# Two-layer masked graph attention with residuals over 64 graphs

A Trainium2 kernel in Tile, and a series of changes to it. Each change is traced through the code, then its result is given.

The kernel takes two graphs per step for 32 steps, and an event list sorted by `(period * PERIOD + place, len(events))` fixes the order in which the steps' pieces are written. TensorE does projections, scores, transposes and weighted sums; VectorE and ScalarE evacuate PSUM, and together with GpSimd they mask, exponentiate, normalise and form block sums. Many products over blocks of two by two use seven block products in place of eight, with sums held in blocks 3 to 6 of `hT`, `oT0` and `oT1`. `tc.manual_schedule` keeps the written order on the four compute engines, dependency tracking places the semaphores, and pools with one to four slots per tag limit how far steps overlap. The fast path uses exponentials without a maximum, records `extremes`, and `general_path` recomputes everything if a limit is passed.

## The inputs

The reference program's inputs, by name, type and shape:

~~~text
x: float32 [64, 256, 512]
adj: bool [64, 256, 256]
L0_gnn_Wq: float32 [512, 256]
L0_gnn_Wk: float32 [512, 256]
L0_gnn_Wv: float32 [512, 256]
L0_gnn_Wo: float32 [256, 512]
L0_gnn_bo: float32 [512]
L1_gnn_gamma: float32 [512]
L1_gnn_beta: float32 [512]
L1_gnn_w_qkv: float32 [1536, 512]
L1_gnn_w_out: float32 [512, 512]
L1_gnn_b_out: float32 [512]
~~~

## The kernel

This version passes the check below.

~~~python
from contextlib import ExitStack
import concourse.bass as bass
import concourse.tile as tile
from concourse import mybir
from concourse.masks import make_identity
from concourse._compat import with_exitstack
FP = mybir.dt.float32
BF = mybir.dt.bfloat16
U8 = mybir.dt.uint8
I32 = mybir.dt.int32
AF = mybir.ActivationFunctionType
ALU = mybir.AluOpType
EPS = 1e-5
BIG = 1e30
SMAX = 3e38
LIMIT = 1e20
@with_exitstack
def general_path(
    ctx: ExitStack,
    tc: tile.TileContext,
    x: bass.AP,
    adj: bass.AP,
    wq: bass.AP,
    wk: bass.AP,
    wv: bass.AP,
    wo: bass.AP,
    bo: bass.AP,
    gamma: bass.AP,
    beta: bass.AP,
    w_qkv: bass.AP,
    w_out: bass.AP,
    b_out: bass.AP,
    out: bass.AP,
):
    nc = tc.nc
    P = 128
    B, N, D = x.shape
    DH = 64
    G = 2
    NIC = N // P
    NT = G * NIC
    T = G * N
    NC = D // P
    I0 = wq.shape[1]
    I1 = w_out.shape[1]
    PR0, PR1 = I0 // P, I1 // P
    SCALE = DH ** -0.5
    const = ctx.enter_context(tc.tile_pool(name="gconst", bufs=1))
    io = ctx.enter_context(tc.tile_pool(name="gio", bufs=1))
    act = ctx.enter_context(tc.tile_pool(name="gact", bufs=1))
    sm = ctx.enter_context(tc.tile_pool(name="gsm", bufs=2))
    stat = ctx.enter_context(tc.tile_pool(name="gstat", bufs=2))
    ps_sc = ctx.enter_context(tc.tile_pool(name="gps_sc", bufs=3, space=bass.MemoryType.PSUM))
    ps_pt = ctx.enter_context(tc.tile_pool(name="gps_pt", bufs=2, space=bass.MemoryType.PSUM))
    ps_mm = ctx.enter_context(tc.tile_pool(name="gps_mm", bufs=3, space=bass.MemoryType.PSUM))
    ident = const.tile([P, P], FP, name="ident")
    make_identity(nc, ident)
    offdiag = const.tile([P, NIC, N], FP, name="offdiag")
    nc.gpsimd.memset(offdiag, 1.0)
    for t in range(NIC):
        nc.gpsimd.tensor_scalar(
            offdiag[:, t, t * P:(t + 1) * P], ident, -1.0, 1.0, op0=ALU.mult, op1=ALU.add
        )
    mhalf = const.tile([P, NT], FP, name="mhalf")
    nc.gpsimd.memset(mhalf, -0.5)
    wqkv0 = const.tile([P, NC, 3, I0], FP, name="wqkv0")
    for k, w in enumerate((wq, wk, wv)):
        nc.scalar.dma_start(wqkv0[:, :, k, :], w.rearrange("(c p) o -> p c o", p=P))
    wo0 = const.tile([P, PR0, D], FP, name="wo0")
    nc.scalar.dma_start(wo0, wo.rearrange("(c p) o -> p c o", p=P))
    def row(v, name):
        t = const.tile([P, D], FP, name=name)
        nc.scalar.dma_start(t, bass.AP(tensor=v.tensor, offset=v.offset, ap=[[0, P], [1, D]]))
        return t
    bo_b = row(bo, "bo_b")
    bout_b = row(b_out, "bout_b")
    gb = const.tile([P, 2, NC], FP, name="gb")
    wqkv1 = const.tile([P, NC, 3 * I1], FP, name="wqkv1")
    wo1 = const.tile([P, PR1, D], FP, name="wo1")
    def late_weights():
        gbr = const.tile([2 * NC, P], FP, name="gbr")
        nc.scalar.dma_start(gbr[:NC], gamma.rearrange("(c p) -> c p", p=P))
        nc.scalar.dma_start(gbr[NC:], beta.rearrange("(c p) -> c p", p=P))
        pg = ps_mm.tile([P, 2, NC], FP, name="mm")
        nc.tensor.transpose(pg.rearrange("p a c -> p (a c)"), gbr, ident[:2 * NC, :2 * NC])
        nc.vector.tensor_copy(gb, pg)
        for src, dst in ((w_qkv, wqkv1), (w_out, wo1)):
            rows, nin = src.shape[0] // P, src.shape[1] // P
            for r0 in range(0, rows, 4):
                wr = act.tile([P, 4, src.shape[1]], FP, name="wr", tag=("h1", "oT1")[r0 // 4 % 2])
                nc.scalar.dma_start(wr, src[r0 * P:(r0 + 4) * P].rearrange("(r p) i -> p r i", p=P))
                for c in range(nin):
                    pw = ps_mm.tile([P, 4 * P], FP, name="mm")
                    for r in range(4):
                        nc.tensor.transpose(
                            pw[:, r * P:(r + 1) * P], wr[:, r, c * P:(c + 1) * P], ident
                        )
                    nc.vector.tensor_copy(dst[:, c, r0 * P:(r0 + 4) * P], pw)
    def moments(src, name):
        mv = stat.tile([P, NT, 2], FP, name=name)
        for t in range(NT):
            bs = stat.tile([P, 6], FP, name="bs")
            nc.vector.bn_stats(bs, src[:, t, :])
            nc.vector.bn_aggr(mv[:, t, :], bs)
        return mv
    def rsqrt(var, name):
        r = stat.tile([P, NT], FP, name=name)
        nc.gpsimd.tensor_tensor(r, var, mhalf, ALU.pow)
        return r
    def center_scale(dst, src, mv, r):
        for t in range(NT):
            nc.vector.tensor_scalar(
                dst[:, t, :], src[:, t, :], mv[:, t, 0:1], r[:, t:t + 1],
                op0=ALU.subtract, op1=ALU.mult,
            )
    def transposed(h, name, evacuate):
        hT = act.tile([P, NC, T], FP, name=name)
        for c in range(NC):
            ph = ps_mm.tile([P, T], FP, name="mm")
            for t in range(NT):
                nc.tensor.transpose(ph[:, t * P:(t + 1) * P], h[:, t, c * P:(c + 1) * P], ident)
            evacuate(hT[:, c, :], ph, c)
        return hT
    def project(hT, w, inner, lyr):
        pairs = inner // P
        qT = act.tile([P, pairs, T], FP, name=f"qT{lyr}")
        kT = act.tile([P, pairs, T], FP, name=f"kT{lyr}")
        v = act.tile([P, NT, inner], FP, name=f"v{lyr}")
        for pr in range(pairs):
            for k, dst in ((0, qT), (1, kT)):
                pp = ps_mm.tile([P, T], FP, name="mm")
                for c in range(NC):
                    nc.tensor.matmul(
                        pp, w(c, k)[:, pr * P:(pr + 1) * P], hT[:, c, :],
                        start=(c == 0), stop=(c == NC - 1),
                    )
                nc.scalar.copy(dst[:, pr, :], pp)
        for t in range(NT):
            pv = ps_mm.tile([P, T], FP, name="mm")
            for c in range(NC):
                nc.tensor.matmul(
                    pv[:, :inner], hT[:, c, t * P:(t + 1) * P], w(c, 2),
                    start=(c == 0), stop=(c == NC - 1),
                )
            nc.scalar.copy(v[:, t, :], pv[:, :inner])
        return qT, kT, v
    def probs(qT, kT, neg, g, pr):
        sc = [ps_sc.tile([P, NIC, N], FP, name="sc") for _ in range(2)]
        for ic in range(NIC):
            for e in range(2):
                rows = slice(e * DH, (e + 1) * DH)
                i0 = g * N + ic * P
                nc.tensor.matmul(
                    sc[e][:, ic, :], qT[rows, pr, i0:i0 + P], kT[rows, pr, g * N:(g + 1) * N],
                    start=True, stop=True,
                )
        pm = sm.tile([P, 2, NIC, N], FP, name="pm")
        st = stat.tile([P, 3, 2, NIC], FP, name="st")
        for e in range(2):
            for ic in range(NIC):
                nc.vector.tensor_tensor_reduce(
                    out=pm[:, e, ic, :], in0=sc[e][:, ic, :], in1=neg[:, g * NIC + ic, :],
                    scale=-SCALE, scalar=SMAX, op0=ALU.add, op1=ALU.min,
                    accum_out=st[:, 0, e, ic:ic + 1],
                )
                nc.scalar.activation(
                    pm[:, e, ic, :], pm[:, e, ic, :], AF.Exp,
                    bias=st[:, 0, e, ic:ic + 1], scale=-1.0,
                    accum_out=st[:, 1, e, ic:ic + 1],
                )
            nc.vector.reciprocal(st[:, 2, e, :], st[:, 1, e, :])
            for ic in range(NIC):
                nc.vector.tensor_scalar(
                    pm[:, e, ic, :], pm[:, e, ic, :], st[:, 2, e, ic:ic + 1], None, op0=ALU.mult
                )
        return pm
    def weigh(pm, v, oT, g, pr):
        pT = sm.tile([P, 2, NIC, N], FP, name="pT")
        for e in range(2):
            pp = ps_pt.tile([P, NIC, N], FP, name="pt")
            for jc in range(NIC):
                for ic in range(NIC):
                    nc.tensor.transpose(
                        pp[:, jc, ic * P:(ic + 1) * P], pm[:, e, ic, jc * P:(jc + 1) * P], ident
                    )
            nc.vector.tensor_copy(pT[:, e], pp)
        po = ps_mm.tile([P, T], FP, name="mm")
        for jc in range(NIC):
            for e in range(2):
                c0 = pr * P + e * DH
                nc.tensor.matmul(
                    po[e * DH:(e + 1) * DH, :N], v[:, g * NIC + jc, c0:c0 + DH], pT[:, e, jc, :],
                    start=(jc == 0), stop=(jc == NIC - 1),
                )
        nc.scalar.copy(oT[:, pr, g * N:(g + 1) * N], po[:, :N])
    def attend(qkv, neg, pairs, lyr):
        qT, kT, v = qkv
        oT = act.tile([P, pairs, T], FP, name=f"oT{lyr}")
        units = [(g, pr) for g in range(G) for pr in range(pairs)]
        pending = []
        for u in units:
            pending.append((probs(qT, kT, neg, *u), u))
            if len(pending) > 2:
                pm, w = pending.pop(0)
                weigh(pm, v, oT, *w)
        for pm, w in pending:
            weigh(pm, v, oT, *w)
        return oT
    def combine(oT, w, pairs, res):
        for t in range(NT):
            po = ps_mm.tile([P, T], FP, name="mm")
            for pr in range(pairs):
                nc.tensor.matmul(
                    po[:, :D], oT[:, pr, t * P:(t + 1) * P], w[:, pr, :],
                    start=(pr == 0), stop=(pr == pairs - 1),
                )
            nc.vector.tensor_tensor(res[:, t, :], po[:, :D], res[:, t, :], ALU.add)
    def prepare(xt, ad):
        n0 = io.tile([P, NT, N], FP, name="n0")
        nc.gpsimd.tensor_scalar(n0, ad, -1.0, BIG, op0=ALU.add, op1=ALU.mult)
        n1 = io.tile([P, NT, N], FP, name="n1")
        for g in range(G):
            nc.gpsimd.tensor_tensor(
                n1[:, g * NIC:(g + 1) * NIC, :], n0[:, g * NIC:(g + 1) * NIC, :], offdiag, ALU.mult
            )
        mv = moments(xt, "mv0")
        ve = stat.tile([P, NT], FP, name="ve0")
        nc.vector.tensor_scalar(ve, mv[:, :, 1], EPS, None, op0=ALU.add)
        h = act.tile([P, NT, D], FP, name="h0")
        center_scale(h, xt, mv, rsqrt(ve, "r0"))
        for t in range(NT):
            nc.gpsimd.tensor_tensor(xt[:, t, :], xt[:, t, :], bo_b, ALU.add)
        hT = transposed(
            h, "hT0", lambda d, p, c: nc.scalar.activation(d, p, AF.Relu)
        )
        qkv = project(hT, lambda c, k: wqkv0[:, c, k, :], I0, 0)
        return n0, n1, qkv
    def layer1_front(x1):
        mv = moments(x1, "mv1")
        ge = act.tile([P, NT, D], FP, name="h1")
        for t in range(NT):
            nc.vector.tensor_scalar(
                ge[:, t, :], x1[:, t, :], mv[:, t, 0:1], 0.0, op0=ALU.subtract, op1=ALU.max
            )
        mg = moments(ge, "mg")
        ve = stat.tile([P, NT], FP, name="ve1")
        nc.vector.tensor_scalar(ve, mv[:, :, 1], EPS, EPS, op0=ALU.add, op1=ALU.mult)
        nc.vector.tensor_tensor(ve, ve, mg[:, :, 1], ALU.add)
        center_scale(ge, ge, mg, rsqrt(ve, "r1"))
        for t in range(NT):
            nc.gpsimd.tensor_tensor(x1[:, t, :], x1[:, t, :], bout_b, ALU.add)
        return ge
    def layer1_project(ge):
        hT = transposed(
            ge, "hT1",
            lambda d, p, c: nc.vector.tensor_scalar(
                d, p, gb[:, 0, c:c + 1], gb[:, 1, c:c + 1], op0=ALU.mult, op1=ALU.add
            ),
        )
        return project(hT, lambda c, k: wqkv1[:, c, k * I1:(k + 1) * I1], I1, 1)
    late_weights()
    with tc.For_i(0, B, G) as first:
        graphs = bass.ds(first, G)
        xt = io.tile([P, NT, D], FP, name="xt")
        nc.sync.dma_start(xt, x[graphs].rearrange("g (t p) d -> p (g t) d", p=P))
        ad = io.tile([P, NT, N], U8, name="ad")
        nc.sync.dma_start(ad, adj[graphs].rearrange("g (t p) j -> p (g t) j", p=P))
        n0, n1, qkv0 = prepare(xt, ad)
        oT0 = attend(qkv0, n0, PR0, 0)
        combine(oT0, wo0, PR0, xt)
        qkv1 = layer1_project(layer1_front(xt))
        oT1 = attend(qkv1, n1, PR1, 1)
        combine(oT1, wo1, PR1, xt)
        nc.sync.dma_start(out[graphs].rearrange("g (t p) d -> p (g t) d", p=P), xt)
@with_exitstack
def fast_path(
    ctx: ExitStack,
    tc: tile.TileContext,
    x: bass.AP,
    adj: bass.AP,
    wq: bass.AP,
    wk: bass.AP,
    wv: bass.AP,
    wo: bass.AP,
    bo: bass.AP,
    gamma: bass.AP,
    beta: bass.AP,
    w_qkv: bass.AP,
    w_out: bass.AP,
    b_out: bass.AP,
    out: bass.AP,
    ident: bass.AP,
    extremes: bass.AP,
):
    nc = tc.nc
    P = 128
    B, N, D = x.shape
    DH = 64
    G = 2
    NSTEP = B // G
    NIC = N // P
    NT = G * NIC
    T = G * N
    NC = D // P
    I0 = wq.shape[1]
    I1 = w_out.shape[1]
    PR0, PR1 = I0 // P, I1 // P
    SCALE = DH ** -0.5
    const = ctx.enter_context(tc.tile_pool(name="const", bufs=1))
    io = ctx.enter_context(tc.tile_pool(name="io", bufs=2))
    act = ctx.enter_context(tc.tile_pool(name="act", bufs=1))
    sm = ctx.enter_context(tc.tile_pool(name="sm", bufs=2))
    stat = ctx.enter_context(tc.tile_pool(name="stat", bufs=4))
    dram = ctx.enter_context(tc.tile_pool(name="dram", bufs=2, space=bass.MemoryType.DRAM))
    ps_sc = ctx.enter_context(tc.tile_pool(name="ps_sc", bufs=4, space=bass.MemoryType.PSUM))
    ps_mm = ctx.enter_context(tc.tile_pool(name="ps_mm", bufs=1, space=bass.MemoryType.PSUM))
    ctx.enter_context(tc.manual_schedule(engines={mybir.EngineType.PE, mybir.EngineType.DVE, mybir.EngineType.Activation, mybir.EngineType.Pool}))
    banks, held = ["m0", "m1", "m2", "m3"], set()
    def mm_tile(shape, dt=FP, hold=False):
        tag = next(b for b in banks if b not in held)
        banks.remove(tag)
        banks.append(tag)
        if hold:
            held.add(tag)
        return ps_mm.tile(shape, dt, name="mm", tag=tag)
    identb = const.tile([P, P], BF, name="identb")
    nc.vector.tensor_copy(identb, ident)
    offdiag = const.tile([P, G, P], BF, name="offdiag")
    for g in range(G):
        nc.vector.tensor_scalar(offdiag[:, g, :], ident, -1.0, 1.0, op0=ALU.mult, op1=ALU.add)
    ones = const.tile([P, 32], FP, name="ones")
    nc.vector.memset(ones, 1.0)
    mhalf = const.tile([P, NT], FP, name="mhalf")
    nc.gpsimd.memset(mhalf, -0.5)
    NB = 7
    A_OF = {(0, 0): 0, (0, 1): 1, (1, 0): 2, (1, 1): 3}
    B_OF = ((0, 8, 7), (1, 3, 1))
    O_OF = ((0, 6, 5), (1, 3, 1))
    PRODUCT = {1: (0, 0), 2: (1, 1), 3: (6, 2), 4: (3, 6), 5: (2, 3), 6: (4, 4), 7: (5, 5)}
    def weight_sum(eng, w, i):
        n, a, b, op = (
            (5, 0, 2, ALU.subtract), (2, 2, 3, ALU.add), (4, 2, 0, ALU.subtract), (6, 1, 4, ALU.subtract),
        )[i]
        eng.tensor_tensor(w[:, n], w[:, a], w[:, b], op)
    def act_sums0(b, eng=nc.gpsimd):
        eng.tensor_tensor(b[:, 3], b[:, 7 if b.shape[1] > NB else 5], b[:, 0], ALU.subtract)
    def act_sums1(b, eng=nc.gpsimd):
        eng.tensor_tensor(b[:, 4], b[:, 2], b[:, 3], ALU.subtract)
        eng.tensor_tensor(b[:, 5], b[:, 2], b[:, 7 if b.shape[1] > NB else 5], ALU.subtract)
        eng.tensor_tensor(b[:, 6], b[:, 1], b[:, 4], ALU.subtract)
    H0, H1, HD = I0 // 2, I1 // 2, D // 2
    HC, HP0, HP1 = NC // 2, PR0 // 2, PR1 // 2
    wqk0 = const.tile([P, NB, HC, 2, H0], FP, name="wqk0")
    wv0 = const.tile([P, NC, I0], FP, name="wv0")
    wo0 = const.tile([P, NB, HP0, HD], FP, name="wo0")
    wqkv1 = const.tile([P, NB, HC, 3, H1], FP, name="wqkv1")
    wo1 = const.tile([P, NB, HP1, HD], FP, name="wo1")
    bo_b = const.tile([P, D], FP, name="bo_b")
    bout_b = const.tile([P, D], FP, name="bout_b")
    gb = const.tile([P, 2, NC], FP, name="gb")
    def first_weights():
        for i in range(2):
            for k, w in enumerate((wq, wk)):
                nc.sync.dma_start(
                    wqk0[:, 2 * i:2 * i + 2, :, k, :].rearrange("p j c o -> p (j c) o"),
                    w[:, i * H0:(i + 1) * H0].rearrange("(c p) o -> p c o", p=P),
                )
        nc.scalar.dma_start(wv0, wv.rearrange("(c p) o -> p c o", p=P))
        for i in range(2):
            nc.scalar.dma_start(
                wo0[:, 2 * i:2 * i + 2].rearrange("p j c o -> p (j c) o"),
                wo[:, i * HD:(i + 1) * HD].rearrange("(c p) o -> p c o", p=P),
            )
        for v, t in ((bo, bo_b), (b_out, bout_b)):
            nc.scalar.dma_start(t, bass.AP(tensor=v.tensor, offset=v.offset, ap=[[0, P], [1, D]]))
        gbr = sm.tile([2 * NC, P], FP, name="gbr", tag="inv", bufs=1)
        nc.scalar.dma_start(gbr[:NC], gamma.rearrange("(c p) -> c p", p=P))
        nc.scalar.dma_start(gbr[NC:], beta.rearrange("(c p) -> c p", p=P))
        return gbr
    def gamma_beta(gbr):
        pg = mm_tile([P, 2, NC])
        nc.tensor.transpose(pg.rearrange("p a c -> p (a c)"), gbr, ident[:2 * NC, :2 * NC])
        nc.vector.tensor_copy(gb, pg)
    def weight_loads():
        pair = act.tile([P, 2, 4, D], FP, name="wr", tag="oT1")
        blocks = [
            pair[:, 0], pair[:, 1],
            act.tile([P, 4, D], FP, name="wr", tag="v1"), io.tile([P, 4, D], FP, name="wr", tag="xt"),
        ]
        for n, wr in enumerate(blocks):
            src, r0 = (w_qkv, 4 * n) if n < 3 else (w_out, 0)
            nc.scalar.dma_start(wr, src[r0 * P:(r0 + 4) * P].rearrange("(r p) i -> p r i", p=P))
        return blocks
    def weight_block(wr, n, c):
        pw = mm_tile([P, 4 * P])
        for r in range(4):
            nc.tensor.transpose(pw[:, r * P:(r + 1) * P], wr[:, r, c * P:(c + 1) * P], ident)
        for i in range(2):
            blk = A_OF[i, c // HC]
            dst = wqkv1[:, blk, c % HC, n, :] if n < 3 else wo1[:, blk, c % HC, :]
            copy = nc.vector.tensor_copy if i == 0 and c % 2 == 0 else nc.scalar.copy
            copy(dst, pw[:, i * H1:(i + 1) * H1])
    S = [dict() for _ in range(NSTEP)]
    def load_h(s):
        h = act.tile([P, NT, D], FP, name="h")
        src = x[s * G:(s + 1) * G].rearrange("g (t p) d -> p (g t) d", p=P)
        if s == 0:
            for t in range(NT):
                nc.sync.dma_start(h[:, t, :], src[:, t, :])
        else:
            nc.sync.dma_start(h, src)
        ad = io.tile([P, NT, N], U8, name="ad", bufs=1)
        nc.sync.dma_start(ad, adj[s * G:(s + 1) * G].rearrange("g (t p) j -> p (g t) j", p=P))
        S[s].update(h=h, ad=ad)
    def load_x(s):
        xt = io.tile([P, NT, D], FP, name="xt")
        nc.sync.dma_start(xt, x[s * G:(s + 1) * G].rearrange("g (t p) d -> p (g t) d", p=P))
        S[s]["xt"] = xt
    def first_bias(s):
        xt = S[s]["xt"]
        for t in range(NT):
            nc.gpsimd.tensor_tensor(xt[:, t, :], xt[:, t, :], bo_b, ALU.add)
    def adjacency_cast(s):
        S[s]["adb"] = act.tile([P, NT, N], BF, name="adb", tag="ab")
        nc.gpsimd.tensor_copy(S[s]["adb"], S[s]["ad"])
    def neighbours(s, g):
        st = S[s]
        if g == 0:
            st["any"] = stat.tile([P, NT], BF, name="any_of", bufs=2)
        rows = slice(g * NIC, (g + 1) * NIC)
        nc.vector.tensor_reduce(
            st["any"][:, rows], st["ad"][:, rows], axis=mybir.AxisListType.X, op=ALU.max
        )
    def spread_neighbours(s):
        row = dram.tile([NT, P], BF, name="row")
        nc.sync.dma_start(row.rearrange("t p -> p t"), S[s]["any"])
        ne = S[s]["ne"] = act.tile([P, T], BF, name="ne")
        nc.sync.dma_start(ne, bass.AP(tensor=row.tensor, offset=row.offset, ap=[[0, P], [1, T]]))
    def adjacency_turn(s):
        adb = S[s]["adb"]
        pa = mm_tile([P, NIC, G, N], BF)
        for g in range(G):
            for kc in range(NIC):
                for ic in range(NIC):
                    nc.tensor.transpose(
                        pa[:, kc, g, ic * P:(ic + 1) * P],
                        adb[:, g * NIC + ic, kc * P:(kc + 1) * P], identb,
                    )
        S[s]["adT"] = act.tile([P, NIC, G, N], BF, name="adT", tag="ab")
        nc.scalar.copy(S[s]["adT"], pa)
    def masks(s):
        st = S[s]
        adT = st["adT"]
        n1 = st["n1"] = act.tile([P, NIC, G, N], BF, name="n1", bufs=3)
        n0 = st["n0"] = act.tile([P, NIC, G, N], BF, name="n0")
        nc.gpsimd.tensor_scalar(n1, adT, -1.0, BIG, op0=ALU.add, op1=ALU.mult)
        for kc in range(NIC):
            nc.gpsimd.tensor_tensor(
                n0[:, kc].rearrange("p g n -> p (g n)"),
                n1[:, kc].rearrange("p g n -> p (g n)"), st["ne"], ALU.mult,
            )
        for kc in range(NIC):
            v = n1[:, kc, :, kc * P:(kc + 1) * P]
            nc.gpsimd.tensor_tensor(v, v, offdiag, ALU.mult)
    def moments(mv, src, t):
        bs = stat.tile([P, 6], FP, name="bs", bufs=2)
        nc.vector.bn_stats(bs, src[:, t, :])
        nc.vector.bn_aggr(mv[:, t, 0:2], bs)
    def row_scales(s, var):
        st = S[s]
        st["r"] = stat.tile([P, NT], FP, name="r", bufs=2)
        st["mr"] = stat.tile([P, NT], FP, name="mr", bufs=2)
        nc.gpsimd.tensor_tensor(st["r"], var, mhalf, ALU.pow)
        nc.gpsimd.tensor_scalar(
            st["mr"], st["mean"][:, :, 0], -1.0, 0.0, op0=ALU.mult, op1=ALU.add
        )
        nc.gpsimd.tensor_tensor(st["mr"], st["mr"], st["r"], ALU.mult)
    def scale_row(s, t):
        h, r, mr = S[s]["h"], S[s]["r"][:, t:t + 1], S[s]["mr"][:, t:t + 1]
        if s == 0 and t % 2:
            nc.vector.tensor_scalar(h[:, t, :], h[:, t, :], r, mr, op0=ALU.mult, op1=ALU.add)
        else:
            nc.scalar.activation(h[:, t, :], h[:, t, :], AF.Identity, bias=mr, scale=r)
    def norm0(s, t):
        st = S[s]
        if t == 0:
            st["mean"] = stat.tile([P, NT, 2], FP, name="mv0", bufs=2)
        moments(st["mean"], st["h"], t)
        if t == NT - 1:
            ve = stat.tile([P, NT], FP, name="ve", bufs=2)
            nc.gpsimd.tensor_scalar(
                ve, st["mean"][:, :, 1], EPS, 1.0, op0=ALU.add, op1=ALU.mult
            )
            row_scales(s, ve)
    NORM1 = (2, 3, 0, 1)
    def norm1(s, k):
        st, x1, t = S[s], S[s]["xt"], NORM1[k]
        if k == 0:
            st["mv"] = stat.tile([P, NT, 3], FP, name="mv1", bufs=2)
            st["mean"] = stat.tile([P, NT, 2], FP, name="mg", bufs=2)
            st["h"] = act.tile([P, NT, D], FP, name="h")
        mv, h = st["mv"], st["h"]
        moments(mv, x1, t)
        nc.scalar.mul(mv[:, t, 2:3], mv[:, t, 0:1], -1.0)
        nc.scalar.activation(h[:, t, :], x1[:, t, :], AF.Relu, bias=mv[:, t, 2:3])
    def second_bias(s, t):
        x1 = S[s]["xt"]
        nc.gpsimd.tensor_tensor(x1[:, t, :], x1[:, t, :], bout_b, ALU.add)
    def norm1_rest(s, k):
        st, t = S[s], NORM1[k]
        mv, mg, h = st["mv"], st["mean"], st["h"]
        moments(mg, h, t)
        if k == NT - 1:
            ve = stat.tile([P, NT], FP, name="ve", bufs=2)
            nc.gpsimd.tensor_scalar(ve, mv[:, :, 1], EPS, EPS, op0=ALU.add, op1=ALU.mult)
            nc.gpsimd.tensor_tensor(ve, ve, mg[:, :, 1], ALU.add)
            row_scales(s, ve)
    def transpose_h(s, lyr, c):
        st = S[s]
        if c == 0:
            st["hT"] = act.tile([P, NB + 1, HC, N], FP, name="hT")
        ph = mm_tile([P, G, N])
        pv = ph.rearrange("p g n -> p (g n)")
        for t in range(NT):
            nc.tensor.transpose(pv[:, t * P:(t + 1) * P], st["h"][:, t, c * P:(c + 1) * P], ident)
        b0, b1, step = B_OF[c // HC]
        dst = st["hT"][:, b0:b1:step, c % HC, :]
        if lyr == 0:
            nc.scalar.activation(dst, ph, AF.Relu)
        else:
            nc.scalar.activation(
                dst, ph, AF.Identity, bias=gb[:, 1, c:c + 1], scale=gb[:, 0, c:c + 1]
            )
    def evacuate(n, bank, region):
        r11, r12, r21, r22 = region
        add = nc.vector.tensor_tensor
        if n == 1:
            nc.scalar.copy(r21, bank)
        elif n == 6:
            add(r21, bank, r21, ALU.add)
        elif n == 5:
            add(r22, bank, r21, ALU.add)
        elif n == 7:
            add(r22, bank, r22, ALU.add)
        elif n == 2:
            nc.scalar.copy(r11, bank)
        elif n == 3:
            add(r12, bank, r21, ALU.add)
        else:
            add(r21, bank, r21, ALU.add)
    def accumulate(n, bank, region, u, last):
        r11, r12, r21, r22 = region
        add = nc.vector.tensor_tensor
        if n == 1:
            nc.scalar.copy(u, bank)
        elif n == 6:
            add(u, bank, u, ALU.add)
        elif n in (5, 7):
            add(r22, bank, r22, ALU.add)
        elif n == 2:
            add(r11, bank, r11, ALU.add)
        elif n == 4:
            add(r21, bank, r21, ALU.add)
        else:
            add(r12, bank, r12, ALU.add)
        sums = SUM_U_LAST if last else SUM_U
        if n in sums:
            r = region[sums[n]]
            (nc.vector if last else nc.gpsimd).tensor_tensor(r, r, u, ALU.add)
    SUM_U = {7: 3, 3: 1, 4: 2}
    SUM_U_LAST = {6: 1, 7: 3, 4: 2}
    SHARED = {2: 1, 4: 7, 3: 5}
    def bank_of(st, key, n, width):
        if n not in SHARED:
            hold = n in SHARED.values()
            bank = mm_tile([P, 2, width], hold=hold)
            if hold:
                st[key, n] = bank, banks[-1]
            return bank, True
        bank, tag = st.pop((key, SHARED[n]))
        held.remove(tag)
        banks.remove(tag)
        banks.append(tag)
        return bank, False
    def project_qk(s, lyr, a, n):
        st = S[s]
        half, w = (PR0, PR1)[lyr] // 2, (wqk0, wqkv1)[lyr]
        if n == 1:
            for pr in (a, a + half):
                st["qk", lyr, pr] = sm.tile([P, 2, T], FP, name="qk", bufs=2)
        t0, t1 = st["qk", lyr, a], st["qk", lyr, a + half]
        bank, first = bank_of(st, ("qk", a), n, N)
        wa, ba = PRODUCT[n]
        for k in range(2):
            for c in range(HC):
                nc.tensor.matmul(
                    bank[:, k, :], w[:, wa, c, k, a * P:(a + 1) * P], st["hT"][:, ba, c, :],
                    start=first and (k, c) == (0, 0), stop=(k, c) == (1, HC - 1),
                    skip_group_check=True,
                )
        def rest():
            evacuate(n, bank, (t0[:, :, :N], t0[:, :, N:], t1[:, :, :N], t1[:, :, N:]))
            if lyr == 0 and n in (3, 4):
                t = t0 if n == 3 else t1
                nc.gpsimd.tensor_tensor(t[:, 0, :], t[:, 0, :], st["ne"], ALU.mult)
        return rest
    def token_rows(out_tile, width):
        return [
            out_tile[:, j * NIC:(j + 1) * NIC, i * width:(i + 1) * width]
            for i in range(2) for j in range(2)
        ]
    def project_v0(s, t):
        st = S[s]
        if t == 0:
            st["v0"] = act.tile([P, NT, I0], FP, name="v0")
        bank = mm_tile([P, I0])
        for c in range(NC):
            b0, _, step = B_OF[c // HC]
            i = t % NIC * P
            nc.tensor.matmul(
                bank, st["hT"][:, b0 + t // NIC * step, c % HC, i:i + P], wv0[:, c, :],
                start=(c == 0), stop=(c == NC - 1),
            )
        return lambda: nc.scalar.copy(st["v0"][:, t, :], bank)
    def project_v1(s, n):
        st = S[s]
        if n == 1:
            st["v1"] = act.tile([P, NT, I1], FP, name="v1")
        bank, first = bank_of(st, "v", n, H1)
        wa, ba = PRODUCT[n]
        for t in range(NIC):
            for c in range(HC):
                nc.tensor.matmul(
                    bank[:, t, :], st["hT"][:, ba, c, t * P:(t + 1) * P], wqkv1[:, wa, c, 2, :],
                    start=first and (t, c) == (0, 0), stop=(t, c) == (NIC - 1, HC - 1),
                    skip_group_check=True,
                )
        return lambda: evacuate(n, bank, token_rows(st["v1"], H1))
    def combine(s, lyr, n):
        st = S[s]
        if n == 1:
            st["u"] = sm.tile([P, NIC, HD], FP, name="u", bufs=1)
        oT, w, half = st[f"oT{lyr}"], (wo0, wo1)[lyr], (HP0, HP1)[lyr]
        bank, first = bank_of(st, "c", n, HD)
        wa, ba = PRODUCT[n]
        for t in range(NIC):
            for c in range(half):
                nc.tensor.matmul(
                    bank[:, t, :], oT[:, ba, c, t * P:(t + 1) * P], w[:, wa, c, :],
                    start=first and (t, c) == (0, 0), stop=(t, c) == (NIC - 1, half - 1),
                    skip_group_check=True,
                )
        last = (s, lyr) == (NSTEP - 1, 1)
        return lambda: accumulate(n, bank, token_rows(st["xt"], HD), st["u"], last)
    def store_block(s, i, j):
        rows, cols = slice(j * NIC, (j + 1) * NIC), slice(i * HD, (i + 1) * HD)
        nc.sync.dma_start(
            out[s * G + j, :, cols].rearrange("(t p) d -> p t d", p=P), S[s]["xt"][:, rows, cols]
        )
    def store(s):
        nc.sync.dma_start(
            out[s * G:(s + 1) * G].rearrange("g (t p) d -> p (g t) d", p=P), S[s]["xt"]
        )
    units = [0]
    def scores(s, lyr, pr):
        st = S[s]
        qk = st.pop(("qk", lyr, pr))
        sc = [[ps_sc.tile([P, NIC, N], FP, name="sc") for e in range(2)] for g in range(G)]
        for g in range(G):
            for kc in range(NIC):
                for e in range(2):
                    rows = slice(e * DH, (e + 1) * DH)
                    k0 = g * N + kc * P
                    nc.tensor.matmul(
                        sc[g][e][:, kc, :], qk[rows, 1, k0:k0 + P],
                        qk[rows, 0, g * N:(g + 1) * N], start=True, stop=True,
                    )
        p = [sm.tile([P, G, NIC, N], FP, name="p", bufs=4) for _ in range(2)]
        pd = sm.tile([P, 2, G, N], FP, name="pd", bufs=1)
        st["sc", lyr, pr], st["p", lyr, pr] = sc, (p, pd)
    def mask_scores(s, lyr, pr, g):
        st = S[s]
        sc, (p, pd), neg = st["sc", lyr, pr][g], st["p", lyr, pr], st[f"n{lyr}"]
        for e in range(2):
            nc.vector.tensor_tensor(p[e][:, g], sc[e], neg[:, :, g, :], ALU.add)
    def exponentials(s, lyr, pr, g):
        p, pd = S[s]["p", lyr, pr]
        for e in range(2):
            nc.scalar.activation(p[e][:, g], p[e][:, g], AF.Exp, scale=SCALE)
    def engine_of(s, lyr, pr):
        return nc.vector if (s, lyr) == (NSTEP - 1, 1) and pr in (1, 3) else nc.gpsimd
    def key_halves(s, lyr, pr, e):
        p, pd = S[s]["p", lyr, pr]
        engine_of(s, lyr, pr).tensor_tensor(pd[:, e], p[e][:, :, 0, :], p[e][:, :, 1, :], ALU.add)
    def weigh(s, lyr, pr, first):
        st = S[s]
        p, pd = st.pop(("p", lyr, pr))
        po = ps_sc.tile([P, G, N], FP, name="sc")
        for g in range(G):
            for kc in range(NIC):
                for r0 in range(0, P, 32):
                    nc.tensor.matmul(
                        po[r0:r0 + 32, g, :],
                        st[f"v{lyr}"][:, g * NIC + kc, pr * P + r0:pr * P + r0 + 32],
                        p[r0 // DH][:, g, kc, :], start=(kc == 0), stop=(kc == NIC - 1),
                    )
        if lyr == 0:
            if first:
                st["oT0"] = act.tile([P, NB, HP0, N], FP, name="oT0")
        elif first:
            st["oT1"] = act.tile([P, NB, HP1, N], FP, name="oT1")
        half = (HP0, HP1)[lyr]
        b0, b1, step = O_OF[pr // half]
        dst = st[f"oT{lyr}"][:, b0:b1:step, pr % half, :]
        nc.scalar.copy(dst, po)
        sums = mm_tile([P, N])
        for g in range(G):
            for e in range(2):
                r0 = 32 * (2 * g + e)
                nc.tensor.matmul(
                    sums[r0:r0 + 32, :], ones, pd[:, e, g, :], start=True, stop=True
                )
        st["dst", lyr, pr] = dst, sums
    def invert(s, lyr, pr):
        st = S[s]
        dst, sums = st["dst", lyr, pr]
        inv = sm.tile([P, N], FP, name="inv", bufs=1)
        for i in range(2):
            nc.vector.reciprocal(inv[:, i * P:(i + 1) * P], sums[:, i * P:(i + 1) * P])
        nc.vector.tensor_tensor_reduce(
            out=sums, in0=sums, in1=inv, scale=1.0, scalar=0.0, op0=ALU.add, op1=ALU.max,
            accum_out=extremes[:, units[0]:units[0] + 1],
        )
        units[0] += 1
        invb = sm.tile([P, G, N], FP, name="invb", bufs=1)
        for g in range(G):
            for e in range(2):
                r0 = 32 * (2 * g + e)
                for d0 in range(e * DH, (e + 1) * DH, 32):
                    queue = nc.scalar if d0 % DH and (s, lyr, pr) == (NSTEP - 1, 1, 3) else nc.sync
                    queue.dma_start(invb[d0:d0 + 32, g, :], inv[r0:r0 + 32, :])
        st["dst", lyr, pr] = dst, invb
    def normalise(s, lyr, pr):
        dst, invb = S[s].pop(("dst", lyr, pr))
        engine_of(s, lyr, pr).tensor_tensor(dst, dst, invb, ALU.mult)
    PERIOD = 6.2
    LAST = 0.001
    events = []
    def at(period, place, fn, *args):
        events.append((period * PERIOD + place, len(events), fn, args))
    def at_dense(period, place, length, fn, *args):
        rest = []
        at(period, place, lambda: rest.append(fn(*args)))
        at(period, place + length - LAST, lambda: rest[0]())
    def at_set(period, place, order, fn, *args):
        for i, n in enumerate(order):
            at_dense(period, place + i / 7, 1 / 7, fn, *args, n)
    SET = (1, 6, 5, 2, 7, 3, 4)
    SETC = (1, 5, 2, 6, 7, 3, 4)
    SETC0 = (1, 6, 5, 2, 7, 3, 4)
    def visit(period, w, prev, cur):
        w -= 0.0003
        if 0 <= prev[0] < NSTEP:
            at(period, w, weigh, *prev)
            last = prev[:2] == (NSTEP - 1, 1)
            at(period, w + (0.05 if last and prev[2] in (1, 3) else 0), invert, *prev[:3])
            at(period, w + (0.63 if prev[1:3] == (1, 1) else 0.55), normalise, *prev[:3])
        if 0 <= cur[0] < NSTEP:
            at(period, w, scores, *cur)
            at(period, w, mask_scores, *cur, 0)
            at(period, w + 0.05, exponentials, *cur, 0)
            at(period, w + 1 / 7, mask_scores, *cur, 1)
            at(period, w + 0.18, exponentials, *cur, 1)
            at(period, w + 0.2, key_halves, *cur, 0)
            at(period, w + 0.3, key_halves, *cur, 1)
    AT_C0, AT_Q0, AT_V0, AT_H1, AT_C1 = 3.0, 3.64, 4.64, 5.2, 5.201
    for s in range(-1, NSTEP):
        p = s
        if s >= 0:
            visit(p, 0.0, (s + 1, 0, 0, True), (s + 1, 0, 1))
            visit(p, 1.0, (s + 1, 0, 1, False), (s, 1, 0))
        visit(p, 2.0, (s, 1, 0, True), (s, 1, 2))
        visit(p, 3.0, (s, 1, 2, False), (s, 1, 1))
        visit(p, AT_Q0, (s, 1, 1, False), (s, 1, 3))
        if s >= 0:
            visit(p, AT_V0, (s, 1, 3, False), (s + 2, 0, 0))
    visit(-2, AT_V0, (-1, 0, 0, True), (0, 0, 0))
    visit(-2, AT_H1, (0, 0, 0, True), (0, 0, 1))
    visit(-2, AT_H1 + 0.67, (0, 0, 1, False), (-1, 0, 0))
    visit(-1, 2.3, (-1, 0, 0, False), (1, 0, 0))
    for s in range(NSTEP):
        p = s - 2
        if s == 1:
            p -= 3.93 / PERIOD
        at(p - 1 if s != 1 else -2, 5.7 if s != 1 else 3.2, load_h, s)
        at(p, (2.9, 2.4)[s] if s < 2 else 0.2, adjacency_cast, s)
        for t in range(NT):
            at(p, 0.5 + 0.4 * t if s != 1 else 1.8 + 0.2 * t, norm0, s, t)
            at(p, 2.3 + 0.1 * t if s != 1 else 2.6 + 0.1 * t, scale_row, s, t)
        for g in range(G):
            at(p, (1.8, 2.7)[s] if s < 2 else 0.58 + 0.14 * g, neighbours, s, g)
        at(p, (1.81, 2.71)[s] if s < 2 else 0.75, spread_neighbours, s)
        at(p, (3.146, 3.584)[s] if s < 2 else 2.2, adjacency_turn, s)
        at(p, (3.3, 3.727)[s] if s < 2 else 2.75, masks, s)
        for c in range(NC):
            at(p, AT_C0 + 0.001 * c, transpose_h, s, 0, c)
        at(p, AT_C0 + 0.1, lambda s=s: act_sums0(S[s]["hT"]))
        at(p, AT_C0 + (0.2 if s < 2 else 0.35), lambda s=s: act_sums1(S[s]["hT"]))
        at_set(p, AT_Q0 if s != 1 else 3.3, SET, project_qk, s, 0, 0)
        for t in range(NT):
            at_dense(p, AT_V0 + 0.14 * t, 0.14, project_v0, s, t)
        p = s - 1
        if s == 0:
            p -= 2.23 / PERIOD
        at(p, 1.0 if s else 0.0, load_x, s)
        at(p, 1.8 if s else 0.8, first_bias, s)
        place = 1.75 if s else 2.48
        at(p, place, lambda s=s: act_sums0(S[s]["oT0"]))
        at(p, place + 0.01, lambda s=s: act_sums1(S[s]["oT0"]))
        for i, n in enumerate(SETC0):
            at_dense(p, AT_C0 + 0.14 + i / 14, 1 / 14, combine, s, 0, n)
        for t in range(NT):
            at(p, (3.8, 3.82, 3.94, 3.96)[t], norm1, s, t)
            at(p, (4.08, 4.1, 4.22, 4.24)[t], norm1_rest, s, t)
            at(p, 4.0 + 0.08 * t, second_bias, s, t)
            at(p, 4.6 + 0.1 * t, scale_row, s, t)
        for c in range(NC):
            at(p, AT_H1 + 0.0001 * c, transpose_h, s, 1, c)
        at(p, AT_C1 + 0.15, lambda s=s: act_sums0(S[s]["hT"]))
        at(p, AT_C1 + 0.5, lambda s=s: act_sums1(S[s]["hT"]))
        p = s
        at_set(p, 0.0, SET, project_qk, s, 1, 0)
        at_set(p, 1.0, SET, project_v1, s)
        at_set(p, 2.0, SET, project_qk, s, 1, 1)
        at(p, 4.55, lambda s=s: act_sums0(S[s]["oT1"], engine_of(s, 1, 1)))
        if s < NSTEP - 1:
            at(p, AT_C1 + 0.1, lambda s=s: act_sums1(S[s]["oT1"]))
            at_set(p, AT_C1, SETC, combine, s, 1)
            at(p, 6.3, store, s)
        else:
            at(p, AT_C1 + 0.4, lambda s=s: act_sums1(S[s]["oT1"], nc.vector))
            at_set(p, AT_C1, (1, 5, 2, 3, 6, 7, 4), combine, s, 1)
            for n, (i, j) in enumerate(((0, 0), (0, 1), (1, 1), (1, 0))):
                at(p, AT_C1 + (3, 6, 6, 7)[n] / 7, store_block, s, i, j)
    gbr, blocks = [], []
    at(-3, 5.71, lambda: gbr.append(first_weights()))
    for i in range(4):
        at(-2, 2.75, weight_sum, nc.vector, wqk0, i)
        at(-2, AT_V0, weight_sum, nc.vector, wo0, i)
    at(-2, 3.5, lambda: blocks.extend(weight_loads()))
    at(-2, AT_V0 + 0.2, lambda: gamma_beta(gbr[0]))
    for i in range(16):
        place = 3.3 - 3.93 + 1 / 7 - 0.0005 if i < 4 else 0.2 + 0.07 * i if i < 8 else 1.34 + 0.1 * (i - 8)
        at(-1, place, lambda i=i: weight_block(blocks[i // 4], i // 4, i % 4))
    for i in range(4):
        at(-1, 0.1 + 0.01 * i, weight_sum, nc.vector, wqkv1[:, :, :, 0, :], i)
        at(-1, 1.0 + 0.01 * i, weight_sum, nc.vector, wqkv1[:, :, :, 1, :], i)
        at(0, 0.2 + i / 7, weight_sum, nc.vector, wqkv1[:, :, :, 2, :], i)
        at(0, 1.3 + 0.5 * i, weight_sum, nc.gpsimd, wo1, i)
    for _, _, fn, args in sorted(events, key=lambda e: e[:2]):
        fn(*args)
def kernel_body(tc, *args):
    nc = tc.nc
    B, N, _ = args[0].shape
    P = 128
    with tc.tile_pool(name="guard", bufs=1) as guard:
        extremes = guard.tile([P, B // 2 * 6], FP, name="extremes")
        ident = guard.tile([P, P], FP, name="ident")
        make_identity(nc, ident)
        fast_path(tc, *args, ident, extremes)
        safe = guard.tile([1, 1], I32, name="safe")
        with tc.tile_pool(name="gps", bufs=1, space=bass.MemoryType.PSUM) as ps:
            top = guard.tile([P, 1], FP, name="top")
            nc.vector.tensor_reduce(top, extremes, axis=mybir.AxisListType.X, op=ALU.max)
            row = ps.tile([1, P], FP, name="row")
            nc.tensor.transpose(row, top, ident)
            all_top = guard.tile([1, 1], FP, name="all_top")
            nc.vector.tensor_reduce(all_top, row, axis=mybir.AxisListType.X, op=ALU.max)
            nc.vector.tensor_scalar(safe, all_top, LIMIT, None, op0=ALU.is_le)
        flag = nc.values_load(safe[0:1, 0:1], min_val=0, max_val=1, skip_runtime_bounds_check_because="a comparison gives 0 or 1")
        with tc.If(flag < 1):
            general_path(tc, *args)
_INS = ['x', 'adj', 'L0_gnn_Wq', 'L0_gnn_Wk', 'L0_gnn_Wv', 'L0_gnn_Wo', 'L0_gnn_bo',
        'L1_gnn_gamma', 'L1_gnn_beta', 'L1_gnn_w_qkv', 'L1_gnn_w_out', 'L1_gnn_b_out']
_OUTS = [((64, 256, 512), 'float32')]
def kernel(**inputs):
    import numpy as _np
    import concourse.bacc as _bacc
    import concourse.tile as _tile
    from concourse import mybir as _mybir
    from concourse.bass_utils import run_bass_kernel_spmd as _run
    nc = _bacc.Bacc("TRN2", target_bir_lowering=False, num_devices=1)
    arrays, args = {}, []
    for name in _INS:
        a = _np.ascontiguousarray(inputs[name])
        arrays[f"in_{name}_dram"] = a
        args.append(nc.dram_tensor(f"in_{name}_dram", a.shape, _mybir.dt.from_np(a.dtype), kind="ExternalInput").ap())
    for i, (shape, dtype) in enumerate(_OUTS):
        dt = _mybir.dt.from_np(_np.dtype(dtype))
        args.append(nc.dram_tensor(f"out_{i}_dram", shape, dt, kind="ExternalOutput").ap())
    with _tile.TileContext(nc) as tc:
        kernel_body(tc, *args)
    r = _run(nc, [arrays], core_ids=[0])
    got = tuple(r.results[0][f"out_{i}_dram"] for i in range(len(_OUTS)))
    return got[0]
~~~

## The check

Each version is built for the chip and then run in the instruction-level simulator with its race detector on. The run must end, and the outputs must be finite and agree with the reference within bounds. A version can fail by a data race (a PSUM bank conflict among them), a semaphore race, a deadlock, NaN or inf, wrong values, a read of memory that it has not written, or a refusal by the build. The simulator fills memory that was never written with NaN and refuses most reads of bytes that still belong to an earlier tile. Tile gives a tile its slot at its first write; tiles of one tag take their slots in the order in which the code first writes them, while other ready work may be reordered; a deadlock over slots is found when the kernel is built.

## Change 1, to the kernel above

~~~diff
--- before.py
+++ after.py
@@ -432,9 +432,9 @@
             st["any"][:, rows], st["ad"][:, rows], axis=mybir.AxisListType.X, op=ALU.max
         )
     def spread_neighbours(s):
-        row = dram.tile([NT, P], BF, name="row")
+        row = dram.tile([NT, P], FP, name="row")
         nc.sync.dma_start(row.rearrange("t p -> p t"), S[s]["any"])
-        ne = S[s]["ne"] = act.tile([P, T], BF, name="ne")
+        ne = S[s]["ne"] = act.tile([P, T], FP, name="ne")
         nc.sync.dma_start(ne, bass.AP(tensor=row.tensor, offset=row.offset, ap=[[0, P], [1, T]]))
     def adjacency_turn(s):
         adb = S[s]["adb"]
~~~

The DRAM tile row and the tile ne in spread_neighbours become FP, while st["any"] stays BF. Two things are to be checked: whether the nc.sync.dma_start from st["any"] into row is a transfer that queue may perform with these two dtypes, and whether the wider ne fits in SBUF beside the other pools of fast_path.

`st["any"]` is `stat.tile([P, NT], BF, name="any_of", bufs=2)`, and `row` is now FP. So `nc.sync.dma_start(row.rearrange("t p -> p t"), S[s]["any"])` reads bfloat16 and writes float32. The Trainium skill, in "DMA: Bandwidth & Descriptors", allows a cast during DMA only from GpSimd. This transfer is illegal on `nc.sync`. The next one, `row` into `ne`, is FP on both sides and casts nothing.

`ne` grows from 1,024 to 2,048 bytes per partition. Before the diff, with tiles padded to 32 bytes, `guard` takes 1,376, `const` 88,000, `io` 17,408, `act` 71,680, `sm` 33,792 and `stat` 576. That is 212,832 of the roughly 208 KiB usable, or 212,992. The at most 160 bytes between them cannot hold another 1,024, so `ne` is a second fault.

The cast is met first. A DMA is checked when `fn(*args)` issues it in the event loop, while a pool's size is known only after all its tiles have been requested. The build refuses the DMA.

Verdict: the build refuses it.

Result: the version was refused by the build.

~~~text
ValueError: only gpsimd can initiate dmas that cast (dtypes that differ, or float32r to float32r), but attempted to cast in_=AP(tensor=Tile(name='any_of_145', shape=VecI64([128, 4]), dtype=dt.bfloat16, base_partition=0, manual_sbuf_range=None, manual_base_name=None, donated_from=None), offset=0, ap=[[4, 128], [1, 4]], const_val=None, runtime_checks=(), dep_tracking_offset=None) to out=AP(tensor=Tile(name='row_148', shape=VecI64([4, 128]), dtype=dt.float32, base_partition=0, manual_sbuf_range=None, manual_base_name=None, donated_from=None), offset=0, ap=[[1, 128], [128, 4]], const_val=None, runtime_checks=(), dep_tracking_offset=None)
  line 902, in kernel: kernel_body(tc, *args)
  line 870, in kernel_body: fast_path(tc, *args, ident, extremes)
  line 861, in fast_path: fn(*args)
[cut]
~~~

## Change 2, to the kernel above

~~~diff
--- before.py
+++ after.py
@@ -773,6 +773,9 @@
             at(period, w + 0.18, exponentials, *cur, 1)
             at(period, w + 0.2, key_halves, *cur, 0)
             at(period, w + 0.3, key_halves, *cur, 1)
+            if cur[1:] == (0, 1):
+                at(period + 1, 1.75, lambda: act_sums0(S[cur[0]]["oT0"]))
+                at(period + 1, 1.76, lambda: act_sums1(S[cur[0]]["oT0"]))
     AT_C0, AT_Q0, AT_V0, AT_H1, AT_C1 = 3.0, 3.64, 4.64, 5.2, 5.201
     for s in range(-1, NSTEP):
         p = s
@@ -814,9 +817,6 @@
             p -= 2.23 / PERIOD
         at(p, 1.0 if s else 0.0, load_x, s)
         at(p, 1.8 if s else 0.8, first_bias, s)
-        place = 1.75 if s else 2.48
-        at(p, place, lambda s=s: act_sums0(S[s]["oT0"]))
-        at(p, place + 0.01, lambda s=s: act_sums1(S[s]["oT0"]))
         for i, n in enumerate(SETC0):
             at_dense(p, AT_C0 + 0.14 + i / 14, 1 / 14, combine, s, 0, n)
         for t in range(NT):
~~~

The act_sums0 and act_sums1 calls on oT0 move from the step loop into visit, queued at period + 1, places 1.75 and 1.76. Two things are to be checked: whether both calls precede the layer 0 combine of the same step, which reads blocks 3 to 6, and whether S[cur[0]]["oT0"] still owns its slot when they run.

For s of 1 and up, `combine` on layer 0 runs at period s - 1 from place 3.14 and reads blocks 3 to 6 through `PRODUCT`. `visit` meets (s, 0, 1) at period s - 1, so its calls land at period s, place 1.75, after that `combine`. Blocks 3, 4 and 6, which `weigh` never writes, would be read unwritten. That fault shows only when the kernel runs.

`oT0` has one slot, as `act` has bufs=1. Step 2's tile is first written by ACT's `nc.scalar.copy(dst, po)` in `weigh(2, 0, 0, True)` at period 1, place 0. Step 1's tile still has the moved calls to come at period 1, place 1.75. The copy waits for the slot, and the slot waits for those Pool calls.

Pool issues in written order under `tc.manual_schedule`, so they wait behind `normalise(2, 0, 0)` at period 1, place 0.55, which needs the copy's result. Nothing in the circle can start, and slots are settled at build, before any read.

Verdict: it deadlocks.

Result: the version deadlocked.

~~~text
DeadlockException: Deadlock detected!
Tile ad_2444 (needed by I-2445, InstDMACopy from kernel.py::413) is waiting for a slot of tag 'ad' (without tag= or offset=, a tile's tag is its name) of pool 'io' (bufs=1); all of that tag's slots are held by ad_1629.
Tile oT0_1669 (needed by I-1670, InstTensorCopy from kernel.py::715) is waiting for a slot of tag 'oT0' (without tag= or offset=, a tile's tag is its name) of pool 'act' (bufs=1); all of that tag's slots are held by oT0_853.
Tile xt_2649 (needed by I-2650, InstDMACopy from kernel.py::417) is waiting for a slot of tag 'xt' (without tag= or offset=, a tile's tag is its name) of pool 'io' (bufs=2); all of that tag's slots are held by xt_1019, xt_1834.
If the tiles on a line above must be live at the same time, raise bufs= for their tag or give some of them another tag.
[cut]
~~~

## Change 3, to the kernel above

~~~diff
--- before.py
+++ after.py
@@ -426,7 +426,7 @@
     def neighbours(s, g):
         st = S[s]
         if g == 0:
-            st["any"] = stat.tile([P, NT], BF, name="any_of", bufs=2)
+            st["any"] = stat.tile([P, NT], FP, name="any_of", bufs=2)
         rows = slice(g * NIC, (g + 1) * NIC)
         nc.vector.tensor_reduce(
             st["any"][:, rows], st["ad"][:, rows], axis=mybir.AxisListType.X, op=ALU.max
~~~

The tile any_of in neighbours becomes FP, while row and ne in spread_neighbours stay BF. Two things are to be checked: whether the nc.sync.dma_start from st["any"] into row is a transfer that queue may perform with these two dtypes, and whether ne then holds the exact 0 or 1 of each row for masks and project_qk.

`any_of` is now FP, and `row` stays `dram.tile([NT, P], BF, name="row")`. The line `nc.sync.dma_start(row.rearrange("t p -> p t"), S[s]["any"])` therefore takes float32 from SBUF and delivers bfloat16 to DRAM. The Trainium skill, in "DMA: Bandwidth & Descriptors", ties a source dtype that differs from the destination dtype to the software path of GpSimd; what SP issues is a plain or a transposing copy. This transfer is not one that `nc.sync` may perform.

`nc.vector.tensor_reduce` takes the maximum of the 0 and 1 bytes of `ad`, and both values are exact in float32 and in bfloat16. `row` into `ne` is BF on both sides. `masks` and `project_qk` would multiply by exact 0 or 1. The slot of `any_of` goes from 8 to 16 bytes, both padded to 32, so `stat` does not grow either.

Values and space hold, but `ne` is filled only by way of `row`. Step 0's `spread_neighbours` is the first to issue the cast, and the build refuses it there.

Verdict: the build refuses it.

Result: the version was refused by the build.

~~~text
ValueError: only gpsimd can initiate dmas that cast (dtypes that differ, or float32r to float32r), but attempted to cast in_=AP(tensor=Tile(name='any_of_145', shape=VecI64([128, 4]), dtype=dt.float32, base_partition=0, manual_sbuf_range=None, manual_base_name=None, donated_from=None), offset=0, ap=[[4, 128], [1, 4]], const_val=None, runtime_checks=(), dep_tracking_offset=None) to out=AP(tensor=Tile(name='row_148', shape=VecI64([4, 128]), dtype=dt.bfloat16, base_partition=0, manual_sbuf_range=None, manual_base_name=None, donated_from=None), offset=0, ap=[[1, 128], [128, 4]], const_val=None, runtime_checks=(), dep_tracking_offset=None)
  line 902, in kernel: kernel_body(tc, *args)
  line 870, in kernel_body: fast_path(tc, *args, ident, extremes)
  line 861, in fast_path: fn(*args)
[cut]
~~~

## Change 4, to the kernel above

~~~diff
--- before.py
+++ after.py
@@ -426,15 +426,15 @@
     def neighbours(s, g):
         st = S[s]
         if g == 0:
-            st["any"] = stat.tile([P, NT], BF, name="any_of", bufs=2)
+            st["any"] = stat.tile([P, NT], FP, name="any_of", bufs=2)
         rows = slice(g * NIC, (g + 1) * NIC)
         nc.vector.tensor_reduce(
             st["any"][:, rows], st["ad"][:, rows], axis=mybir.AxisListType.X, op=ALU.max
         )
     def spread_neighbours(s):
-        row = dram.tile([NT, P], BF, name="row")
+        row = dram.tile([NT, P], FP, name="row")
         nc.sync.dma_start(row.rearrange("t p -> p t"), S[s]["any"])
-        ne = S[s]["ne"] = act.tile([P, T], BF, name="ne")
+        ne = S[s]["ne"] = act.tile([P, T], FP, name="ne")
         nc.sync.dma_start(ne, bass.AP(tensor=row.tensor, offset=row.offset, ap=[[0, P], [1, T]]))
     def adjacency_turn(s):
         adb = S[s]["adb"]
@@ -463,13 +463,13 @@
             v = n1[:, kc, :, kc * P:(kc + 1) * P]
             nc.gpsimd.tensor_tensor(v, v, offdiag, ALU.mult)
     def moments(mv, src, t):
-        bs = stat.tile([P, 6], FP, name="bs", bufs=2)
+        bs = stat.tile([P, 6], FP, name="bs")
         nc.vector.bn_stats(bs, src[:, t, :])
         nc.vector.bn_aggr(mv[:, t, 0:2], bs)
     def row_scales(s, var):
         st = S[s]
-        st["r"] = stat.tile([P, NT], FP, name="r", bufs=2)
-        st["mr"] = stat.tile([P, NT], FP, name="mr", bufs=2)
+        st["r"] = stat.tile([P, NT], FP, name="r", bufs=3)
+        st["mr"] = stat.tile([P, NT], FP, name="mr", bufs=3)
         nc.gpsimd.tensor_tensor(st["r"], var, mhalf, ALU.pow)
         nc.gpsimd.tensor_scalar(
             st["mr"], st["mean"][:, :, 0], -1.0, 0.0, op0=ALU.mult, op1=ALU.add
@@ -487,7 +487,7 @@
             st["mean"] = stat.tile([P, NT, 2], FP, name="mv0", bufs=2)
         moments(st["mean"], st["h"], t)
         if t == NT - 1:
-            ve = stat.tile([P, NT], FP, name="ve", bufs=2)
+            ve = stat.tile([P, NT], FP, name="ve0", bufs=2)
             nc.gpsimd.tensor_scalar(
                 ve, st["mean"][:, :, 1], EPS, 1.0, op0=ALU.add, op1=ALU.mult
             )
@@ -511,7 +511,7 @@
         mv, mg, h = st["mv"], st["mean"], st["h"]
         moments(mg, h, t)
         if k == NT - 1:
-            ve = stat.tile([P, NT], FP, name="ve", bufs=2)
+            ve = stat.tile([P, NT], FP, name="ve1", bufs=2)
             nc.gpsimd.tensor_scalar(ve, mv[:, :, 1], EPS, EPS, op0=ALU.add, op1=ALU.mult)
             nc.gpsimd.tensor_tensor(ve, ve, mg[:, :, 1], ALU.add)
             row_scales(s, ve)
@@ -773,6 +773,9 @@
             at(period, w + 0.18, exponentials, *cur, 1)
             at(period, w + 0.2, key_halves, *cur, 0)
             at(period, w + 0.3, key_halves, *cur, 1)
+            if cur[1:] == (0, 1):
+                at(period + 1, 1.75, lambda: act_sums0(S[cur[0]]["oT0"]))
+                at(period + 1, 1.76, lambda: act_sums1(S[cur[0]]["oT0"]))
     AT_C0, AT_Q0, AT_V0, AT_H1, AT_C1 = 3.0, 3.64, 4.64, 5.2, 5.201
     for s in range(-1, NSTEP):
         p = s
@@ -814,9 +817,6 @@
             p -= 2.23 / PERIOD
         at(p, 1.0 if s else 0.0, load_x, s)
         at(p, 1.8 if s else 0.8, first_bias, s)
-        place = 1.75 if s else 2.48
-        at(p, place, lambda s=s: act_sums0(S[s]["oT0"]))
-        at(p, place + 0.01, lambda s=s: act_sums1(S[s]["oT0"]))
         for i, n in enumerate(SETC0):
             at_dense(p, AT_C0 + 0.14 + i / 14, 1 / 14, combine, s, 0, n)
         for t in range(NT):
~~~

any_of, row and ne become FP, bs, r and mr get more slots, ve splits into ve0 and ve1, and oT0's act_sums calls move into visit at period + 1. Two things are to be checked: whether act_sums0 and act_sums1 fill S[cur[0]]["oT0"] before its layer 0 combine and within its slot's lifetime, and whether the larger ne and stat slots fit in SBUF.

For s of 1 and up the moved pair lands at period s, place 1.75, while layer 0's `combine` reads blocks 3 to 6 at period s - 1 from place 3.14, so blocks 3, 4 and 6 would be unwritten. `oT0` has one slot, which step s + 1 claims at period s, place 0. ACT's copy would wait for Pool calls queued behind the `normalise` that reads the copy's result. Both are faults, of the run and of scheduling.

Tiles pad to 32 bytes. `ne` is now 2,048 bytes, so `act` takes 72,704; with `guard` 1,376, `const` 88,000 and `io` 17,408 that makes 179,488. The Trainium skill, in "SBUF — State Buffer", leaves about 208 KiB, 212,992 bytes, so at most 33,504 remain.

`sm` needs 16,384 for `p`, 8,192 for `qk`, 4,096 for `pd`, 2,048 each for `u` and `invb`, and 1,024 for `inv`: 33,792. It lacks at least 288 bytes. Pools must have room before their slots can be scheduled, so the build refuses `sm` first.

Verdict: the build refuses it.

Result: the version was refused by the build.

~~~text
ValueError: Not enough space for pool "sm" with 33 kb per partition, max_allocated=0 in MemoryType.SB. There was 32.5625 kb per partition left
  Pool allocated at kernel.py:312
  line 902, in kernel: kernel_body(tc, *args)
  line 866, in kernel_body: with tc.tile_pool(name="guard", bufs=1) as guard:
~~~

## Change 5, to the kernel above

~~~diff
--- before.py
+++ after.py
@@ -770,8 +770,8 @@
             at(period, w, mask_scores, *cur, 0)
             at(period, w + 0.05, exponentials, *cur, 0)
             at(period, w + 1 / 7, mask_scores, *cur, 1)
-            at(period, w + 0.18, exponentials, *cur, 1)
-            at(period, w + 0.2, key_halves, *cur, 0)
+            at(period, w + 0.22, exponentials, *cur, 1)
+            at(period, w + 0.23, key_halves, *cur, 0)
             at(period, w + 0.3, key_halves, *cur, 1)
     AT_C0, AT_Q0, AT_V0, AT_H1, AT_C1 = 3.0, 3.64, 4.64, 5.2, 5.201
     for s in range(-1, NSTEP):
@@ -820,9 +820,9 @@
         for i, n in enumerate(SETC0):
             at_dense(p, AT_C0 + 0.14 + i / 14, 1 / 14, combine, s, 0, n)
         for t in range(NT):
-            at(p, (3.8, 3.82, 3.94, 3.96)[t], norm1, s, t)
-            at(p, (4.08, 4.1, 4.22, 4.24)[t], norm1_rest, s, t)
-            at(p, 4.0 + 0.08 * t, second_bias, s, t)
+            at(p, (3.79, 3.8, 3.93, 3.94)[t], norm1, s, t)
+            at(p, (4.075, 4.22, 4.23, 4.36)[t], norm1_rest, s, t)
+            at(p, AT_V0 + 0.01 * t, second_bias, s, t)
             at(p, 4.6 + 0.1 * t, scale_row, s, t)
         for c in range(NC):
             at(p, AT_H1 + 0.0001 * c, transpose_h, s, 1, c)
~~~

The places of exponentials for g = 1, key_halves for e = 0, norm1, norm1_rest and second_bias are changed, with the NORM1 order kept. Two things are to be checked: whether second_bias changes xt only after norm1 has read every row and before layer 1's combine, and whether both exponentials calls are issued before key_halves reads p[e].

`norm1(s, k)` reads row `NORM1[k]` of `xt` in `bn_stats` on VectorE and in the Relu on ACT, at places 3.79, 3.8, 3.93 and 3.94. `second_bias` rewrites row t on Pool at 4.64 to 4.67 of the same period. Every write is written after all four reads, and dependency tracking makes it wait for them. Layer 0's last `accumulate` stands at 3.639, and layer 1's `combine` at period s, place 5.201. `norm1_rest`, at 4.075 to 4.36, reads `h` and `mv`, and its k = 3 call forms `r` before `scale_row` at 4.6. The bias is added once, between the two.

`mask_scores` fills `p[e][:, g]` at w and w + 1/7, and `exponentials` follow at w + 0.05 and w + 0.22. `key_halves` reads both graphs of `p[e]` at w + 0.23 and w + 0.3, after both. The previous unit's `weigh` reads the one `pd` slot at w, before it is rewritten. The closest visits are 0.56 apart, so the next `weigh` finds both halves of `pd` written.

Verdict: it passes the check.

Result: the version passed the check.
